# A change to a kernel

A Trainium2 kernel in raw Bass. Each change is traced through the code before it is run; then its result is given, and at the end why.

## The inputs

The reference program's inputs, by name, type and shape:

~~~text
L0_attn_a_x: float32 [1, 2048, 128]
L0_attn_a_W_qkv: float32 [128, 384]
L0_attn_a_q_scale: float32 [128]
L0_attn_a_k_scale: float32 [128]
L0_attn_a_W_out: float32 [128, 128]
L0_attn_b_key_w: float32 [128, 128]
L0_attn_b_key_b: float32 [128]
L0_attn_b_vq_w: float32 [256, 128]
L0_attn_b_out_w: float32 [128, 128]
L0_attn_b_out_b: float32 [128]
L0_ffn_W_r: float32 [128, 128]
L0_ffn_W_k: float32 [128, 128]
L0_ffn_W_v: float32 [128, 128]
L0_ffn_mu_r: float32 [128]
L0_ffn_mu_k: float32 [128]
L1_attn_a_Wq: float32 [128, 128]
L1_attn_a_Wk: float32 [128, 128]
L1_attn_a_Wv: float32 [128, 128]
L1_attn_a_Wo: float32 [128, 128]
L1_attn_a_gn_w: float32 [128]
L1_attn_a_gn_b: float32 [128]
L1_attn_b_Wq: float32 [128, 128]
L1_attn_b_Wk: float32 [128, 128]
L1_attn_b_Wv: float32 [128, 128]
L1_attn_b_Wo: float32 [128, 128]
L1_attn_b_gamma: float32 [128]
L1_attn_b_beta: float32 [128]
L1_attn_b_Wg1: float32 [128, 8]
L1_attn_b_Wg2: float32 [8, 128]
L1_ffn_gate_w: float32 [128, 8]
L1_ffn_w1: float32 [8, 128, 512]
L1_ffn_w2: float32 [8, 512, 128]
L1_ffn_w3: float32 [8, 128, 512]
~~~

## The kernel

This version passes the check below. Parts that the changes do not touch are left out, as marked.

~~~python
import concourse.bass as bass
from concourse import mybir
from contextlib import ExitStack
FP32 = mybir.dt.float32
BF16 = mybir.dt.bfloat16
FP16 = mybir.dt.float16
U32 = mybir.dt.uint32
ACT = mybir.ActivationFunctionType
ALU = mybir.AluOpType
AX = mybir.AxisListType
T = 2048
D = 128
H = 16
HD = D // H
P = 128
NT = T // P
CH = 512
NC = T // CH
TPC = CH // P
E = 8
F = 512
NF = F // P
TOP = 2
ST = TOP * NT + E - 1
PARTS = 3
PRODUCTS = [(0, 0), (1, 0), (2, 0), (0, 1), (1, 1), (0, 2)]
PAIRS = H // 2
MROW = len(PRODUCTS) * HD
KROWS = MROW + PARTS
ONE = 2.0 ** 15
WHOLE = 2.0 ** 11
GH = 4
NG = H // GH
NEG = -1.0e30
MASKED = -1.0e38
C_IDENT = 0
C_PICK = C_IDENT + P
C_HEAD = C_PICK + HD * P
C_RET = C_HEAD + P
# ... lines 40 to 47 stand in the diff
           ("rq", D), ("rk", D), ("rv", D), ("ro", D), ("lq", D), ("lk", D), ("lv", D), ("lo", D), ("lg1", HD),
           ("gate", E)]
VECTORS = ["key_b", "mu_r", "mu_k", "gn_w", "gn_b", "gamma", "beta"]
LOADS = 1 + len(WEIGHTS) + len(VECTORS)
def build(nc, io):
    ctx = ExitStack()
    with ctx:
        def sb(name, shape, dt=FP32):
            return ctx.enter_context(nc.sbuf_tensor(name, shape, dt))
        stage_sems = []
        def sem(name):
            stage_sems.append(nc.alloc_semaphore(name=name))
            return stage_sems[-1]
        def end_stage():
            with nc.Block() as block:
                @block.gpsimd
                def _(pool):
                    nc.clear_and_free_semaphores(stage_sems)
            stage_sems.clear()
        x = sb("x", [P, NT, D])
        xn = sb("xn", [P, NT, D])
# ... lines 69 to 75 stand in the diff
        w["lg2"] = sb("w_lg2", [HD, D])
        vec = sb("vec", [P, len(VECTORS)])
        col = {name: vec[:, i:i + 1] for i, name in enumerate(VECTORS)}
        out_bias = sb("out_bias", [P, D])
        w1 = sb("w1", [P, E, F])
        w3 = sb("w3", [P, E, F])
        w2 = sb("w2", [P, E, NF, D])
        stats = sb("stats", [P, 2 * NT, 6])
        small = sb("small", [P, 10, 2 * NT])
        neghalf = sb("neghalf", [P, NT])
        arena = sb("arena", [P, 24 * 1024 + 8])
        ps = ctx.enter_context(nc.psum_tensor("ps", [P, 8, CH], FP32))
        ident = cst[:, C_IDENT:C_IDENT + P]
        pick = cst[:, C_PICK:C_PICK + HD * P].rearrange("p (e m) -> p e m", e=HD)
        head_mean = cst[:, C_HEAD:C_HEAD + P]
# ... lines 91 to 98 stand in the diff
        moe_loaded = ctx.enter_context(nc.semaphore("moe_loaded"))
        class Chain:
            def __init__(self, eng, s):
                self.eng, self.s, self.n = eng, s, 0
            def __call__(self, ins):
                self.n += 1
                ins.then_inc(self.s, 1)
                self.eng.wait_ge(self.s, self.n)
        class Norm:
            def __init__(self, name, src, dst, n, eps, banks=(0, 1)):
                self.src, self.dst, self.n, self.eps, self.banks = src, dst, n, eps, banks
# ... lines 110 to 115 left out
            def vector(self, dve, after=lambda g: None):
# ... lines 117 to 129 left out
                for g in range(n // 4):
                    dve.wait_ge(self.rstd_ready, g + 1)
                    for t in range(4 * g, 4 * g + 4):
                        ins = nc.vector.tensor_scalar(self.dst[:, t, :], self.src[:, t, :], small[:, 0, t:t + 1],
# ... lines 134 to 141 left out
            def tensor(self, pe, groups=None):
                for g in groups or range(self.n // 4):
# ... lines 144 to 146 left out
                    for i in range(4):
                        ins = nc.tensor.transpose(ps[:, self.banks[g % 2], i * P:(i + 1) * P],
                                                  self.dst[:, 4 * g + i, :], ident)
# ... lines 150 to 155 left out
            for t in tiles:
                ins = nc.vector.bn_stats(stats[:, t, :], src[:, t, :])
            return ins
        def x_statistics(dve, added, c):
            if c >= 0:
                dve.wait_ge(added, c + 1)
# ... lines 162 to 236 stand in the diff
                    if sj == GH:
# ... lines 238 to 250 stand in the diff
            Qs, Ks = (arena[:, i * QK:(i + 1) * QK].bitcast(FP16).rearrange("p (n t) -> p n t", n=PAIRS) for i in (0, 1))
            at = 2 * QK
            parts = arena[:, at:at + 3 * 2 * CH].bitcast(FP16).rearrange("p (b s r t) -> p b s r t", b=2, s=2, r=PARTS)
            at += 3 * 2 * CH
            probs = arena[:, at:at + 2 * GH * CH].rearrange("p (b j q) -> p b j q", b=2, j=GH)
            rest = arena[:, at:at + 2 * 2 * CH].rearrange("p (b s t) -> p b s t", b=2, s=2)
            at += 2 * GH * CH
            osb = arena[:, at:at + 2 * CH].rearrange("p (b q) -> p b q", b=2)
# ... lines 259 to 261 left out
            with ExitStack() as mem:
                def own(name, shape, dt=FP32):
                    return mem.enter_context(nc.sbuf_tensor(name, shape, dt))
                rec = own("rec", [P, 2, TPC, GH])
                mpart = own("mpart", [P, GH, TPC, NC])
                negmax = own("negmax", [P, 2, GH, TPC])
                mwide = own("mwide", [P, GH, P // GH], FP16)
                mparts = mwide[:, :, 0:PARTS * TPC].rearrange("p j (r t) -> p j r t", r=PARTS)
                mrow = own("mrow", [P, P], FP16)
                ident16 = own("ident16", [P, P], FP16)
                srow = own("srow", [P, 2, D])
                scol = own("scol", [P, 2])
                smax = own("smax", [P, 2])
                srec = own("srec", [P, 2])
                spread = own("spread", [P, 2])
# ... lines 277 to 287 stand in the diff
                x_bias = sem("a_x_bias")
                x_normed = sem("a_x_normed")
                x_turned = sem("a_x_turned")
                x_out = sem("a_x_out")
                projected = sem("a_projected")
                qk_out = sem("a_qk_out")
# ... lines 294 to 307 left out
                with nc.Block() as block:
                    @block.sync
                    def _(sp):
                        for c in range(NC):
                            sp.dma_start(x[:, c * TPC:(c + 1) * TPC, :],
                                         io["x"].rearrange("a (t p) d -> p (a t) d", p=P)[:, c * TPC:(c + 1) * TPC, :]).then_inc(x_loaded[c], 16)
# ... lines 314 to 328 stand in the diff
                        sp.dma_start(out_bias[:], io["out_b"].rearrange("(a n) -> a n", a=1).to_broadcast([P, D])).then_inc(loaded, 16)
                        for i, name in enumerate(VECTORS):
                            sp.dma_start(vec[:, i:i + 1], io[name].rearrange("(n a) -> n a", a=1)).then_inc(loaded, 16)
                        def store(c):
                            row = PAIRS * CH
                            for s in (0, 1):
                                r = 0
                                for n in (3, 2, 1):
                                    for side in (0, 1):
                                        half = slice(side * P // 2, (side + 1) * P // 2)
                                        if s == 0:
# ... lines 340 to 355 stand in the diff
                            stack(c)
                        sp.wait_ge(loaded, 16 * LOADS)
                    @block.gpsimd
                    def _(pool):
                        def x_power(c):
                            pool.wait_ge(x_var, c + 1)
# ... lines 362 to 364 left out
                        def qk_power(c):
                            pool.wait_ge(qk_var, c + 1)
                            for s in (0, 1):
                                o = slice(s * TPC, (s + 1) * TPC)
# ... lines 369 to 375 left out
                        for half in vg:
                            nc.gpsimd.memset(half[:, :, :, HD:HD + 1], 1.0)
                            nc.gpsimd.memset(half[:, :, :, HD + 1:P // GH], 0.0)
                    @block.vector
                    def _(dve):
                        link = Chain(dve, link_sem)
                        def variance(st, sm, eps, half, ready):
# ... lines 383 to 388 left out
                            nc.vector.tensor_scalar(mean, mean, half, None, ALU.mult)
                            link(nc.vector.tensor_scalar(m2, m2, 1.0 / D, eps, ALU.mult, ALU.add))
                            nc.vector.scalar_tensor_tensor(out=var, in0=sq, scalar=0.25, in1=m2, op0=ALU.mult,
                                                           op1=ALU.add).then_inc(ready, 1)
# ... lines 393 to 424 left out
                        def scales():
                            dve.wait_ge(scales_loaded, 64)
                            link(nc.vector.scalar_tensor_tensor(out=srow[:], in0=srow[:], scalar=-1.0, in1=srow[:], op0=ALU.mult, op1=ALU.max))
                            link(nc.vector.tensor_reduce(out=smax[:], in_=srow[:], axis=AX.X, op=ALU.max))
# ... lines 429 to 431 left out
                            link(nc.vector.reciprocal(srec[:], smax[:]))
                            nc.vector.scalar_tensor_tensor(out=spread[:], in0=scol[:], scalar=WHOLE, in1=srec[:], op0=ALU.mult,
                                                           op1=ALU.mult).then_inc(scaled, 1)
                        nc.vector.memset(neghalf[:], -0.5)
                        nc.vector.memset(xt[:, 0:1], 0.0)
                        x_variance(0)
# ... lines 438 to 445 stand in the diff
                        qk_variance(0)
                        qk_variance(1)
                        qk_normalise(0)
                        qk_variance(2)
                        qk_normalise(1)
                        dve.wait_ge(scaled, 1)
# ... lines 452 to 463 left out
                    def _(pe):
                        def turn_x(c):
# ... lines 466 to 468 left out
                            for t in range(TPC):
                                ins = nc.tensor.transpose(ps[:, c % 2, t * P:(t + 1) * P], xn[:, c * TPC + t, :], ident)
# ... lines 471 to 481 left out
                        def turn_qk(c):
                            for s in (0, 1):
# ... lines 484 to 486 left out
                                for t in range(TPC):
                                    ins = nc.tensor.transpose(ps[:, 6 + s, t * P:(t + 1) * P], qk[:, c, s, t, :], ident)
# ... lines 489 to 504 left out
                    def _(act):
# ... lines 506 to 514 left out
                        def take_qkv(c):
                            for i in (0, 1):
                                act.wait_ge(projected, 2 * c + i + 1)
                                two = ps[:, 2 + 2 * i:4 + 2 * i, :]
                                t = slice(2 * i, 2 * i + 2)
# ... lines 520 to 556 left out
                STEPS = [(g, c) for c in range(NC) for g in (0, 1)] + [(g, c) for c in reversed(range(NC)) for g in (2, 3)]
                NS = len(STEPS)
                UNIT = [(k, kt, max(0, (kt - c * TPC) * P)) for k, (_, c) in enumerate(STEPS) for kt in range(TPC * (c + 1))]
                u0 = [next(u for u, unit in enumerate(UNIT) if unit[0] == k) for k in range(NS)] + [len(UNIT)]
                MAXIMA = [(k, t, n, kc, CH if kc < c else (t + 1) * P) for k, (_, c) in enumerate(STEPS)
                          for t in range(TPC) for n in (0, 1) for kc in range(c + 1)]
                m0 = [next(m for m, item in enumerate(MAXIMA) if item[0] == k) for k in range(NS)] + [len(MAXIMA)]
                PLAN = attention_order(STEPS, UNIT, u0, MAXIMA, m0)
                RING = {(p[0], p[1]): m for m, p in enumerate(p for p in PLAN if p[0] in ("max", "turn max", "turn values"))}
# ... lines 566 to 576 left out
                ST, O, RB = 3, 3, 4
                with nc.Block() as block:
                    @block.sync
                    def _(sp):
                        for k, (g, c) in enumerate(STEPS):
                            sp.wait_ge(ring_read, RING["turn max", k] + 1)
                            for j in range(GH):
                                row = 64 * (j % 2) + MROW
                                sp.dma_start(Qs[row:row + PARTS, 2 * g + j // 2, c * CH:(c + 1) * CH],
                                             mrow[j * P // GH:j * P // GH + PARTS * TPC, :]).then_inc(max_set, 16)
                            sp.wait_ge(max_set, 16 * GH * (k + 1))
                    @block.gpsimd
                    def _(pool):
                        n = 0
                        def link(ins):
                            nonlocal n
# ... lines 593 to 595 left out
                        for k in range(NS):
                            m, r1 = negmax[:, 0], negmax[:, 1]
                            pool.wait_ge(max_made, k + 1)
                            if k >= 1:
                                pool.wait_ge(ring_ready, RING["turn max", k - 1] + 1)
# ... lines 601 to 606 left out
                    def _(dve):
                        for what, n, *_ in PLAN:
                            if what not in ("max", "turn max", "turn values"):
                                continue
                            m = RING[what, n]
                            bank = RB + 2 * (m % 2)
                            dve.wait_ge(ring_ready, m + 1)
                            if what == "max":
                                k, t, pl, kc, width = MAXIMA[n]
                                nc.vector.tensor_reduce(out=mpart[:, 2 * pl:2 * pl + 2, t, kc], in_=ps[:, bank:bank + 2, 0:width],
                                                        axis=AX.X, op=ALU.max).then_inc(ring_read, 1)
                                if n + 1 == m0[k + 1]:
# ... lines 619 to 621 left out
                                    nc.vector.tensor_reduce(out=negmax[:, 0], in_=mpart[:, :, :, 0:kc + 1],
                                                            axis=AX.X, op=ALU.max, negate=True).then_inc(max_made, 1)
                                    dve.wait_ge(max_made, k + 1)
                            if what == "turn max":
                                if n >= 1:
                                    dve.wait_ge(max_set, 16 * GH * n)
                                nc.vector.tensor_copy(mrow[:], ps[:, bank, 0:P // 2].bitcast(FP16)).then_inc(ring_read, 1)
                            if what == "turn values":
                                g, c = STEPS[n]
                                o = ps[:, bank, :].rearrange("p (t j m) -> p t j m", t=TPC, j=GH)
                                nc.vector.reciprocal(rec[:, n % 2], o[:, :, :, HD]).then_inc(keep_link, 1)
                                dve.wait_ge(keep_link, n + 1)
                                nc.vector.tensor_tensor(
                                    ctxt[:, c * TPC:(c + 1) * TPC, g * GH * HD:(g + 1) * GH * HD].rearrange("p t (j d) -> p t j d", j=GH),
                                    o[:, :, :, 0:HD],
                                    rec[:, n % 2].rearrange("p t (j a) -> p t j a", a=1).to_broadcast([P, TPC, GH, HD]),
                                    ALU.mult).then_inc(ring_read, 1)
                    @block.tensor
                    def _(pe):
                        def free_slot(what, n):
                            m = RING[what, n]
                            if m >= 2:
                                pe.wait_ge(ring_read, m - 1)
# ... lines 645 to 650 stand in the diff
                            if n == m0[k]:
                                pe.wait_ge(stacked[c], 64)
                            bank = free_slot("max", n)
                            for side in (0, 1):
                                ins = nc.tensor.matmul(ps[:, bank + side, 0:width],
                                                       rows(Qs, side, 2 * g + pl, (c * TPC + t) * P, (c * TPC + t + 1) * P),
# ... lines 657 to 663 stand in the diff
                            g, c = STEPS[k]
                            n = GH * u + j
                            if kt == 0 and j == 0:
                                pe.wait_ge(max_set, 16 * GH * (k + 1))
                            if n >= ST:
                                pe.wait_ge(exp_done, n - ST + 1)
                            diagonal = kt >= c * TPC
# ... lines 671 to 677 stand in the diff
                            g, c = STEPS[k]
                            pe.wait_ge(exp_done, GH * (u + 1))
                            if kt == 0 and k >= 1:
                                pe.wait_ge(o_out, k)
                            for j in range(GH):
                                ins = nc.tensor.matmul(ps[32 * j:32 * j + 32, O, off:CH], vg[kt // (NT // 2)][:, kt % (NT // 2), g * GH + j, :],
                                                       probs[:, u % 2, j, off:CH], start=kt == 0, stop=u + 1 == u0[k + 1])
                            ins.then_inc(pv_done, 1)
                        for what, n, *j in PLAN:
                            if what == "max":
                                scores_for_max(n)
                            if what == "scores":
                                scores(n, j[0])
                            if what == "values":
                                values(n)
                            if what == "turn max":
                                pe.wait_ge(max_split, n + 1)
                                bank = free_slot(what, n)
                                nc.tensor.transpose(ps[:, bank, 0:P // 2].bitcast(FP16),
                                                    mwide[:].rearrange("p j m -> p (j m)"), ident16[:]).then_inc(ring_ready, 1)
                            if what == "turn values":
                                pe.wait_ge(o_out, n + 1)
                                bank = free_slot(what, n)
                                for t in range(TPC):
                                    ins = nc.tensor.transpose(ps[:, bank, t * P:(t + 1) * P], osb[:, n % 2, t * P:(t + 1) * P], ident)
                                ins.then_inc(ring_ready, 1)
                    @block.scalar
                    def _(act):
                        for what, n, *j in PLAN:
                            if what == "scores":
                                k, kt, off = UNIT[n]
                                if n >= 2 and j[0] == 0:
                                    act.wait_ge(pv_done, n - 1)
                                act.wait_ge(st_ready, GH * n + j[0] + 1)
                                nc.scalar.activation(probs[:, n % 2, j[0], off:CH], ps[:, (GH * n + j[0]) % ST, off:CH],
                                                     ACT.Exp, scale=exp_scale[:, 0:1]).then_inc(exp_done, 1)
                            if what == "values":
                                k = UNIT[n][0]
                                if n + 1 == u0[k + 1]:
                                    act.wait_ge(pv_done, n + 1)
                                    if k >= 2:
                                        act.wait_ge(ring_ready, RING["turn values", k - 2] + 1)
                                    nc.scalar.copy(osb[:, k % 2, :], ps[:, O, :]).then_inc(o_out, 1)
                project_out("a_out", ctxt, w["wout"], None)
        def project_out(name, src, weight, source_norm):
            turned = sem(name + "_turned")
            copied = sem(name + "_copied")
            product = sem(name + "_product")
            added = sem(name + "_added")
            with nc.Block() as block:
                @block.sync
                def _(sp):
                    sp.dma_start(w1[:], io["w1"].rearrange("e h f -> h e f")).then_inc(moe_loaded, 16)
                    sp.dma_start(w3[:], io["w3"].rearrange("e h f -> h e f")).then_inc(moe_loaded, 16)
                    sp.dma_start(w2[:], io["w2"].rearrange("e (t f) h -> f e t h", f=P)).then_inc(moe_loaded, 16)
                @block.tensor
                def _(pe):
                    def turn(g):
                        if g >= 2:
                            pe.wait_ge(copied, g - 1)
                        for t in range(TPC):
                            ins = nc.tensor.transpose(ps[:, g % 2, t * P:(t + 1) * P], src[:, g * TPC + t, :], ident)
                        ins.then_inc(turned, 1)
                    turn(0)
                    turn(1)
                    for g in range(NC):
# ... lines 744 to 749 left out
                        ins.then_inc(product, 1)
                        if g + 2 < NC:
                            turn(g + 2)
# ... lines 753 to 758 left out
                def _(dve):
                    for g in range(NC):
                        x_statistics(dve, added, g - 1)
                        dve.wait_ge(product, g + 1)
# ... lines 763 to 765 left out
        def channel_mix(name):
            xr = arena[:, 0:T]
            xk = arena[:, T:2 * T]
            diff = arena[:, 2 * T:3 * T]
            rk = arena[:, 3 * T:4 * T]
            ka = arena[:, 4 * T:5 * T]
            r = arena[:, 5 * T:6 * T]
            rv = arena[:, 6 * T:7 * T]
# ... lines 774 to 784 left out
            with nc.Block() as block:
                @block.vector
                def _(dve):
                    norm.vector(dve)
                    for c in range(NC):
                        o = slice(c * CH, (c + 1) * CH)
# ... lines 791 to 795 left out
                    for c in range(NC):
                        o = slice(c * CH, (c + 1) * CH)
# ... lines 798 to 813 left out
                def _(act):
                    norm.scalar(act)
                    for c in range(NC):
                        o = slice(c * CH, (c + 1) * CH)
# ... lines 818 to 849 left out
        def linear_attention(name, kind):
            wq, wk, wv = {"gated": ("hq", "hk", "hv"), "retention": ("rq", "rk", "rv"), "lightning": ("lq", "lk", "lv")}[kind]
            at = [0]
            def take(words):
                at[0] += words
                return arena[:, at[0] - words:at[0]]
# ... lines 856 to 866 left out
            y = take(T)
            gate = take(T)
# ... lines 869 to 873 left out
            v_dram = nc.dram_tensor(name + "_v", [NC, P, CH], FP32, kind="Internal").ap()
# ... lines 875 to 898 left out
            if kind == "gated":
# ... lines 900 to 902 left out
            with nc.Block() as block:
                @block.gpsimd
                def _(pool):
                    norm.gpsimd(pool)
                    wvT = w[wv][:].rearrange("p (h e) -> p h e", e=HD)
                    if kind == "gated":
# ... lines 909 to 926 left out
                def y_statistics(dve, c):
                    dve.wait_ge(sum_out, c + 1)
                    if kind == "lightning":
# ... lines 930 to 933 left out
                def _(dve):
                    norm.vector(dve)
                    def update(n):
# ... lines 937 to 940 left out
                        elif kind == "lightning":
# ... lines 942 to 981 left out
                def _(act):
# ... lines 983 to 1007 left out
                    for n in range(NC * HD):
# ... lines 1009 to 1015 left out
                        if e == 1 and c + 1 < NC:
# ... lines 1017 to 1019 left out
                            nc.scalar.activation(v_full[:, c % 2, :], ps[:, 0, :],
                                                 ACT.Silu if kind == "lightning" else ACT.Copy).then_inc(v_full_out, 1)
# ... lines 1022 to 1093 left out
                def _(sp):
# ... lines 1095 to 1098 left out
                    for c in range(1, NC):
                        sp.wait_ge(v_full_out, c)
                        sp.dma_start(v_dram[c], v_full[:, (c - 1) % 2, :]).then_inc(v_stored, 16)
                        sp.wait_ge(v_stored, 16 * c)
                        for n in (n for n in by_dma if n // HD == c):
                            m = by_dma.index(n)
                            if m >= VB:
                                sp.wait_ge(upd_ready, by_dma[m - VB] + 1)
# ... lines 1107 to 1112 left out
        def retention_out(name, y, z):
# ... lines 1114 to 1125 left out
            product = sem(name + "_gn_product")
            added = sem(name + "_gn_added")
            with nc.Block() as block:
                @block.vector
                def _(dve):
# ... lines 1131 to 1144 left out
                    for c in range(NC):
                        x_statistics(dve, added, c - 1)
                        dve.wait_ge(product, c + 1)
# ... lines 1148 to 1161 left out
                def _(pe):
# ... lines 1163 to 1166 left out
                    for c in range(NC):
# ... lines 1168 to 1173 left out
                        ins.then_inc(product, 1)
        def lightning_out(name, y, gate):
# ... lines 1176 to 1178 left out
            product = sem(name + "_product")
            added = sem(name + "_added")
            with nc.Block() as block:
                @block.vector
                def _(dve):
# ... lines 1184 to 1188 left out
                    for c in range(NC):
                        x_statistics(dve, added, c - 1)
                        dve.wait_ge(product, c + 1)
# ... lines 1192 to 1208 left out
                def _(pe):
                    norm.tensor(pe)
                    for c in range(NC):
# ... lines 1212 to 1217 left out
                        ins.then_inc(product, 1)
        def experts(name, token_rows, result_rows, last):
            at = [0]
# ... lines 1221 to 1269 left out
            with nc.Block() as block:
                @block.vector
                def _(dve):
                    nc.vector.memset(ones, 1.0)
                    nc.vector.memset(ones8, 1.0)
                    nc.vector.tensor_scalar(before, cst[:, C_QMASK:C_QMASK + P], 0.0, None, ALU.is_lt)
                    nc.vector.tensor_scalar(spare_row, count[:, 0:ST], float(P), row_number, ALU.mult, ALU.add)
# ... lines 1277 to 1281 left out
                    link(nc.vector.tensor_scalar(spare_row, spare_row, float(TOP * T + 1), None, ALU.add))
# ... lines 1283 to 1286 left out
                    def first_max(src, m, onehot):
                        link(nc.vector.tensor_reduce(out=m[:, :, 0], in_=src, axis=AX.X, op=ALU.max))
                        link(nc.vector.tensor_tensor(eq, src, wide(m), ALU.is_equal))
                        link(nc.vector.tensor_tensor(eq, eq, per_expert(rank), ALU.mult))
                        link(nc.vector.tensor_reduce(out=mx[:, :, 0], in_=eq, axis=AX.X, op=ALU.max))
                        link(nc.vector.tensor_tensor(onehot, eq, wide(mx), ALU.is_equal))
                    def multiplier(k, src, m, s):
# ... lines 1294 to 1300 left out
                        link(nc.vector.tensor_reduce(out=s[:, :, 0], in_=ex, axis=AX.X, op=ALU.add))
# ... lines 1302 to 1319 left out
                    link(nc.vector.tensor_reduce(out=tiles, in_=over, axis=AX.X, op=ALU.add))
# ... lines 1321 to 1327 left out
                    link(nc.vector.tensor_reduce(out=spot[:, 0, :], in_=t0, axis=AX.X, op=ALU.add))
                    link(nc.vector.tensor_tensor(t0, oh2, place, ALU.mult))
                    link(nc.vector.tensor_reduce(out=spot[:, 1, :], in_=t0, axis=AX.X, op=ALU.add))
# ... lines 1331 to 1339 left out
                    link(nc.vector.tensor_tensor(hit, same_for_all(count[:, 0:ST], KT), per_token(tile_of, KT, ST), ALU.is_equal))
                    nc.vector.tensor_scalar(who[:, :, 1, :], hit, row_up, None, ALU.mult)
                    nc.vector.scalar_tensor_tensor(out=who[:, :, 0, :], in0=per_token(count[:, 0:KT], KT, ST), scalar=float(P), in1=hit,
                                                   op0=ALU.mult, op1=ALU.mult).then_inc(who_ready, 1)
                    PIECES = 4
                    for i in range(PIECES):
                        n = slice(i * KT // PIECES, (i + 1) * KT // PIECES)
                        nc.vector.tensor_tensor(seats[:, n, :], same_for_all(count, KT // PIECES),
                                                per_token(seat_of[:, n], KT // PIECES, P), ALU.is_equal).then_inc(seats_ready, 1)
                    link(nc.vector.tensor_tensor(passed, count[:, 0:ST].rearrange("p (s a) -> p s a", a=1).to_broadcast([P, ST, E]),
                                                 tiles_upto.rearrange("p (a e) -> p a e", a=1).to_broadcast([P, ST, E]), ALU.is_ge))
                    link(nc.vector.tensor_reduce(out=expert_f, in_=passed, axis=AX.X, op=ALU.add))
                    nc.vector.tensor_scalar(expert_of, expert_f, float(E - 1), None, ALU.min).then_inc(expert_known, 1)
                    dve.wait_ge(holders_found, 1)
                    link(nc.vector.tensor_reduce(out=holder, in_=ps[:, 6, 0:2 * ST].rearrange("p (h s) -> p s h", h=2), axis=AX.X, op=ALU.add))
                    link(nc.vector.tensor_scalar(second, holder, T + 0.5, -float(T), ALU.is_gt, ALU.mult))
# ... lines 1356 to 1366 left out
                    for i in range(ST + 2):
                        if i + 1 < ST:
                            take_turned(i + 1)
                        if i < ST:
# ... lines 1371 to 1383 left out
                    for g in range(NC):
                        dve.wait_ge(y_back[g], 16 * TOP)
                        chunk = slice(g * TPC, (g + 1) * TPC)
# ... lines 1387 to 1397 left out
                def _(pool):
# ... lines 1399 to 1402 left out
                    def gather(s):
                        nc.gpsimd.indirect_dma_start(
                            out=xs[:, s, :], out_offset=None, in_=token_rows,
                            in_offset=bass.IndirectOffsetOnAxis(ap=gather_row[:, s:s + 1], axis=0)).then_inc(gathered[s % AHEAD], 16)
# ... lines 1407 to 1411 left out
                    for s in range(ST):
                        pool.wait_ge(y_ready, s + 1)
                        nc.gpsimd.indirect_dma_start(
                            out=result_rows, out_offset=bass.IndirectOffsetOnAxis(ap=result_row[:, s:s + 1], axis=0),
                            in_=y[:, s % YB, :], in_offset=None).then_inc(y_stored[s % YB], 16)
                        if s + AHEAD < ST:
                            gather(s + AHEAD)
                @block.sync
                def _(sp):
                    for g in range(NC):
                        sp.wait_ge(norm.normed, g + 1)
                        sp.dma_start(token_rows[g * CH:(g + 1) * CH, :].rearrange("(t p) d -> p t d", p=P),
                                     xnt[:, g * TPC:(g + 1) * TPC, :]).then_inc(stored_tokens, 16)
                    for b in range(YB):
                        sp.wait_ge(y_stored[b], 16 * len(range(b, ST, YB)))
                    for g in range(NC):
                        for k in range(TOP):
                            r = k * T + g * CH
                            sp.dma_start(back[:, k, g * TPC:(g + 1) * TPC, :],
                                         result_rows[r:r + CH, :].rearrange("(t p) d -> p t d", p=P)).then_inc(y_back[g], 16)
                    if last:
                        for g in range(NC):
                            sp.wait_ge(x_added, 2 * (g + 1))
                            t = slice(g * TPC, (g + 1) * TPC)
                            sp.dma_start(io["out"].rearrange("a (t p) d -> p (a t) d", p=P)[:, t, :], x[:, t, :]).then_inc(x_stored, 16)
                        sp.wait_ge(x_stored, 16 * NC)
                @block.scalar
                def _(act):
                    norm.scalar(act)
                    for i in range(ST + 1):
                        if i < ST:
# ... lines 1443 to 1462 left out
                def _(pe):
# ... lines 1464 to 1470 left out
                    for t in range(TPC):
                        ins = nc.tensor.transpose(ps[:, 3, t * P:(t + 1) * P], logitsT[:, t * P:(t + 1) * P], ident)
# ... lines 1473 to 1478 left out
                    for n in range(KT):
                        if n % (KT // 4) == 0:
                            pe.wait_ge(seats_ready, n // (KT // 4) + 1)
                        ins = nc.tensor.matmul(ps[:, 6, 0:2 * ST], seats[:, n, :], who[:, n].rearrange("p h s -> p (h s)"),
# ... lines 1483 to 1488 left out
                    def turn_x(s):
# ... lines 1490 to 1492 left out
                        nc.tensor.transpose(ps[:, 6, 0:P], xs[:, s, :], ident).then_inc(x_turned, 1)
                    turn_x(0)
                    for i in range(ST + 2):
                        if i < ST:
# ... lines 1497 to 1504 left out
                        if 0 <= s < ST:
# ... lines 1506 to 1508 left out
                            for f in range(NF):
                                ins = nc.tensor.transpose(ps[:, 4 + s % 2, f * P:(f + 1) * P], hid[:, s % 2, f * P:(f + 1) * P], ident)
                            ins.then_inc(hid_turned, 1)
                        if i + 1 < ST:
# ... lines 1513 to 1532 left out
def constants():
    import numpy as np
    c = np.zeros((P, C_F32), np.float32)
    c[:, C_IDENT:C_IDENT + P] = np.eye(P)
    ch = np.arange(P)
    for e in range(HD):
        c[ch, C_PICK + e * P + ch // HD * HD + e] = 1.0
    c[:, C_HEAD:C_HEAD + P] = (ch[:, None] // HD == ch[None, :] // HD) / HD
    h = ch // HD
    c[:, C_RET] = 1.0 - 2.0 ** (-5.0 - h * (8.0 / H))
    start = 2.0 ** (-2.0 ** (-(np.log2(H) - 3)))
    slope = np.array([start * start ** i for i in range(H)], np.float32) * np.float32(1.0 + 1e-05)
# ... lines 1545 to 1554 stand in the diff
    from concourse.bass_utils import run_bass_kernel_spmd
    a = {k: np.asarray(v) for k, v in inputs.items()}
# ... lines 1557 to 1566 stand in the diff
        "rq": a["L1_attn_a_Wq"].T, "rk": a["L1_attn_a_Wk"].T, "rv": a["L1_attn_a_Wv"].T, "ro": a["L1_attn_a_Wo"].T,
        "lq": a["L1_attn_b_Wq"], "lk": a["L1_attn_b_Wk"], "lv": a["L1_attn_b_Wv"], "lo": a["L1_attn_b_Wo"],
        "lg1": a["L1_attn_b_Wg1"], "lg2": a["L1_attn_b_Wg2"], "gate": a["L1_ffn_gate_w"],
        "out_b": a["L0_attn_b_out_b"], "w1": a["L1_ffn_w1"], "w2": a["L1_ffn_w2"], "w3": a["L1_ffn_w3"],
        "q_scale": a["L0_attn_a_q_scale"][turned], "k_scale": a["L0_attn_a_k_scale"][turned], "key_b": a["L0_attn_b_key_b"],
        "mu_r": a["L0_ffn_mu_r"], "mu_k": a["L0_ffn_mu_k"], "gn_w": a["L1_attn_a_gn_w"], "gn_b": a["L1_attn_a_gn_b"],
# ... lines 1573 to 1575 left out
    arrays, io = {}, {}
    for name, v in given.items():
        v = np.ascontiguousarray(v)
        arrays["in_" + name] = v
        io[name] = nc.dram_tensor("in_" + name, v.shape, mybir.dt.from_np(v.dtype), kind="ExternalInput").ap()
    io["out"] = nc.dram_tensor("out_x", (1, T, D), FP32, kind="ExternalOutput").ap()
    build(nc, io)
    r = run_bass_kernel_spmd(nc, [arrays], core_ids=[0])
    return r.results[0]["out_x"]
~~~

## The check

Each version is built for the chip and then run in the instruction-level simulator with its race detector on. The run must end, and the outputs must be finite and agree with the reference within bounds. A version can fail by a data race, a semaphore race, a deadlock, NaN or inf, wrong values, a read of memory that it has not written, or a refusal by the build. The simulator fills memory that was never written with NaN and refuses most reads of bytes that still belong to an earlier tile.

## Change 1, to the kernel above

~~~diff
--- before.py
+++ after.py
@@ -40,8 +40,7 @@
 C_LT = C_RET + 1
 C_RANK = C_LT + 1
 C_QMASK = C_RANK + E
-C_KMASK = C_QMASK + P
-C_COUNT = C_KMASK + P
+C_COUNT = C_QMASK + P
 C_PART = C_COUNT + P
 C_F32 = C_PART + 1
 WEIGHTS = [("qkv", 3 * D), ("wout", D), ("wr", D), ("wk", D), ("wv", D), ("hk", D), ("hv", D), ("hq", D), ("ho", D),
@@ -69,7 +68,7 @@
         xt = sb("xt", [P, 1 + T])
         xT = xt[:, 1:1 + T]
         cst = sb("cst", [P, C_F32])
-        cstb = sb("cstb", [P, 3 * P], BF16)
+        cstb = sb("cstb", [P, 5 * P], BF16)
         w = {}
         for name, width in WEIGHTS:
             w[name] = sb("w_" + name, [P, width])
@@ -91,8 +90,8 @@
         rank = cst[:, C_RANK:C_RANK + E]
         count = cst[:, C_COUNT:C_PART]
         row_number = cst[:, C_PART:C_PART + 1]
-        identb, qmask, kmask = (cstb[:, i * P:(i + 1) * P] for i in range(3))
-        stacks = [nc.dram_tensor(name, [NC, 2, KROWS, PAIRS * CH], FP16, kind="Internal").ap() for name in ("q_stack", "k_stack")]
+        masks = [(cstb[:, 320 * i:320 * i + P], cstb[:, 320 * i + P:320 * i + 2 * P], cstb[:, 320 * i + 2 * P:320 * (i + 1)]) for i in (0, 1)]
+        stacks = [nc.dram_tensor(name, [NC, 2, MROW, PAIRS * CH], FP16, kind="Internal").ap() for name in ("q_stack", "k_stack")]
         tokens = [nc.dram_tensor(f"tokens{i}", [T, D], FP32, kind="Internal").ap() for i in range(2)]
         results = [nc.dram_tensor(f"results{i}", [(TOP * NT + ST) * P, D], FP32, kind="Internal").ap() for i in range(2)]
         loaded = ctx.enter_context(nc.semaphore("loaded"))
@@ -162,75 +161,76 @@
                 statistics(range(c * TPC, (c + 1) * TPC), x)
         def attention_order(STEPS, UNIT, u0, MAXIMA, m0):
             NS, NU, NM = len(STEPS), len(UNIT), len(MAXIMA)
+            LATENCY, SWITCH, MASK = 0.17, 0.06, 0.12
             plan = []
-            pe, dve, act = 0.0, 0.0, 0.0
+            pe, dve, act, slots = 0.0, 0.0, 0.0, 0
+            row, slot, whole = [0.0, 0.0], [0.0, 0.0], False
             given, su, sj, pv, tm, tv = 0, 0, 0, 0, 0, 0
-            slot = [0.0, 0.0]
-            slots = 0
-            exp_end, pv_end, split_end, set_end, o_end, reduced = [], [], [], [], [], []
-            LATENCY = 0.2
+            exp_end, pv_end, split_end, set_end, o_end = [], [], [], [], []
+            def product(side, columns, diagonal):
+                nonlocal pe
+                start = max(pe, row[side])
+                pe = start + 0.01
+                row[side] = start + columns / 2400 + 0.005 + MASK * diagonal
             while pv < NU or tv < NS:
-                can = []
+                can = {}
                 free = slot[slots % 2]
                 if given < NM:
-                    k = MAXIMA[given][0]
-                    ahead = k - UNIT[min(pv, NU - 1)][0]
-                    if ahead <= 2:
-                        can.append((free, 1, "max"))
+                    can["max"] = (free, dve - 0.72)
                 if tm < len(split_end):
-                    can.append((max(free, split_end[tm]), 0, "turn max"))
+                    can["turn max"] = (max(free, split_end[tm]), -1e9)
                 if tv < len(o_end):
-                    can.append((max(free, o_end[tv]), 0, "turn values"))
-                if su < NU and UNIT[su][0] < len(set_end):
+                    can["turn values"] = (max(free, o_end[tv]), pe + 1.0)
+                if su < NU and UNIT[su][0] < len(set_end) and su - pv < 2:
                     n = GH * su + sj
-                    at = set_end[UNIT[su][0]]
-                    if n >= 3:
-                        at = max(at, exp_end[n - 3] + 0.05)
-                    if su - pv < 2:
-                        can.append((at, 3, "scores"))
+                    can["scores"] = (max(set_end[UNIT[su][0]], exp_end[n - 3] + 0.06 if n >= 3 else 0.0), act - 1.37)
                 if pv < NU and len(exp_end) >= GH * (pv + 1):
                     k = UNIT[pv][0]
-                    at = exp_end[GH * pv + GH - 1] + 0.1
+                    at = exp_end[GH * pv + GH - 1] + 0.06
                     if pv == u0[k] and k >= 1:
                         at = max(at, o_end[k - 1])
-                    can.append((at, 2, "values"))
-                ready = [c for c in can if c[0] <= pe]
-                at, _, what = min(ready, key=lambda c: c[1]) if ready else min(can)
-                pe = max(pe, at)
+                    can["values"] = (at, act + 0.6 * (GH * (pv + 2) - len(exp_end)) - 1.7)
+                ready = [w for w in can if can[w][0] <= pe]
+                what = min(ready, key=lambda w: can[w][1]) if ready else min(can, key=lambda w: can[w])
+                pe = max(pe, can[what][0])
+                if what in ("max", "scores") and whole:
+                    pe += SWITCH
+                    row, whole = [pe, pe], False
+                if what in ("turn max", "turn values", "values") and not whole:
+                    pe, whole = max(pe, *row) + SWITCH, True
                 if what == "max":
-                    k, t, pl, kc, width = MAXIMA[given]
-                    diagonal = kc == STEPS[k][1]
-                    pe += width / 2400 + 0.04 + 0.2 * diagonal
-                    dve = max(dve, pe + LATENCY) + 2 * width / 960 + 0.06
-                    slot[slots % 2] = dve
-                    slots += 1
+                    k, t, n, kc, width = MAXIMA[given]
+                    for side in (0, 1):
+                        product(side, width, kc == STEPS[k][1])
+                    dve = max(dve, max(row) + LATENCY) + 0.166 + 0.0019 * width
+                    slot[slots % 2] = dve + 0.06
                     plan.append((what, given))
                     given += 1
                     if given == m0[k + 1]:
-                        dve += 0.2
-                        split_end.append(dve + 1.5)
+                        dve += 0.25
+                        split_end.append(dve + 1.7)
                 if what == "turn max":
-                    pe += 0.1
+                    pe += 0.12
                     dve = max(dve, pe + LATENCY) + 0.2
-                    slot[slots % 2] = dve
-                    slots += 1
-                    set_end.append(dve + 3.0)
+                    slot[slots % 2] = dve + 0.06
+                    set_end.append(dve + 2.6)
                     plan.append((what, tm))
                     tm += 1
                 if what == "turn values":
                     pe += 1.0
                     dve = max(dve, pe + LATENCY) + 0.6
-                    slot[slots % 2] = dve
-                    slots += 1
+                    slot[slots % 2] = dve + 0.06
                     plan.append((what, tv))
                     tv += 1
+                if what in ("max", "turn max", "turn values"):
+                    slots += 1
                 if what == "scores":
                     k, kt, off = UNIT[su]
-                    pe += (CH - off) / 2400 * 0.8 + 0.02 + 0.1 * (kt >= STEPS[k][1] * TPC)
-                    start = max(act, pe + LATENCY)
+                    product(sj % 2, CH - off, kt >= STEPS[k][1] * TPC)
+                    start = max(act, row[sj % 2] + LATENCY)
                     if sj == 0 and su >= 2:
                         start = max(start, pv_end[su - 2])
-                    act = start + (CH - off) / 960 + 0.03
+                    act = start + 0.227 + 0.00075 * (CH - off)
                     exp_end.append(act)
                     plan.append((what, su, sj))
                     sj += 1
@@ -238,13 +238,13 @@
                         su, sj = su + 1, 0
                 if what == "values":
                     k, _, off = UNIT[pv]
-                    pe += (CH - off) / 500 + 0.1
-                    pv_end.append(pe + 0.1)
+                    pe += (CH - off) / 500 + 0.02
+                    pv_end.append(pe + 0.2)
                     plan.append((what, pv))
                     pv += 1
                     if pv == u0[k + 1]:
-                        act = max(act, pe + LATENCY) + 0.6
-                        o_end.append(act)
+                        act = max(act, pe + LATENCY) + 0.5
+                        o_end.append(act + 0.06)
             return plan
         def softmax_attention():
             QK = PAIRS * T // 2
@@ -277,11 +277,13 @@
                 exp_scale = own("exp_scale", [P, 1])
                 qsmall = own("qsmall", [P, 7, NC, 2 * TPC])
                 xstats = own("xstats", [P, NT, 6])
+                masks32 = own("masks32", [P, 5 * P])
                 x_loaded = [sem(f"x_loaded{c}") for c in range(NC)]
+                masks_loaded = sem("a_masks_loaded")
                 qkv_loaded = sem("a_qkv_loaded")
                 tables_loaded = sem("a_tables_loaded")
                 scales_loaded = sem("a_scales_loaded")
-                extra_stored = sem("a_extra_stored")
+                extra_loaded = sem("a_extra_loaded")
                 link_sem = sem("a_link")
                 x_var = sem("a_x_var")
                 x_rstd = sem("a_x_rstd")
@@ -314,15 +316,14 @@
                             if c == 0:
                                 sp.dma_start(cst[:], io["cst"]).then_inc(tables_loaded, 16)
                                 sp.dma_start(w["qkv"][:], io["qkv"]).then_inc(qkv_loaded, 16)
+                        sp.dma_start(masks32[:], io["masks"]).then_inc(masks_loaded, 16)
                         for i, name in enumerate(("q_scale", "k_scale")):
                             sp.dma_start(srow[:, i, :], io[name].rearrange("(a n) -> a n", a=1).to_broadcast([P, D])).then_inc(scales_loaded, 16)
                             sp.dma_start(scol[:, i:i + 1], io[name].rearrange("(n a) -> n a", a=1)).then_inc(scales_loaded, 16)
-                        for i in (0, 1):
-                            sp.dma_start(
-                                bass.AP(tensor=stacks[i].tensor, offset=MROW * PAIRS * CH,
-                                        ap=[[KROWS * PAIRS * CH, 2 * NC], [1, PARTS * PAIRS * CH]]),
-                                bass.AP(tensor=io["extra"].tensor, offset=i * PARTS * PAIRS * CH,
-                                        ap=[[0, 2 * NC], [1, PARTS * PAIRS * CH]])).then_inc(extra_stored, 16)
+                        for i, stack_of in enumerate((Qs, Ks)):
+                            for side in (0, 1):
+                                row = 64 * side + MROW
+                                sp.dma_start(stack_of[row:row + PARTS].rearrange("r n t -> r (n t)"), io["extra"][i]).then_inc(extra_loaded, 16)
                         for name, _ in WEIGHTS[1:]:
                             sp.dma_start(w[name][:], io[name]).then_inc(loaded, 16)
                         sp.dma_start(w["lg2"][:], io["lg2"]).then_inc(loaded, 16)
@@ -340,16 +341,16 @@
                                             src = parts[half, c % 2, s, 0:n, :]
                                         else:
                                             src = parts[half, c % 2, s, 3 - n:4 - n, :].to_broadcast([P // 2, n, CH])
-                                        sp.dma_start(bass.AP(tensor=stacks[s].tensor, offset=((c * 2 + side) * KROWS + r * HD) * row,
+                                        sp.dma_start(bass.AP(tensor=stacks[s].tensor, offset=((c * 2 + side) * MROW + r * HD) * row,
                                                              ap=[[CH, P // 2], [HD * row, n], [1, CH]]), src).then_inc(stored[c], 16)
                                     r += n
                         def stack(c):
                             sp.wait_ge(stored[c], 16 * 12)
                             for side in (0, 1):
                                 for dst, src in ((Qs, stacks[0]), (Ks, stacks[1])):
-                                    sp.dma_start(dst[64 * side:64 * side + KROWS, :, c * CH:(c + 1) * CH],
+                                    sp.dma_start(dst[64 * side:64 * side + MROW, :, c * CH:(c + 1) * CH],
                                                  src[c, side].rearrange("r (n t) -> r n t", n=PAIRS)).then_inc(stacked[c], 16)
-                        sp.wait_ge(extra_stored, 32)
+                        sp.wait_ge(extra_loaded, 64)
                         for c in range(NC):
                             sp.wait_ge(low, 2 * (c + 1))
                             store(c)
@@ -438,8 +439,8 @@
                         x_variance(1)
                         dve.wait_ge(tables_loaded, 16)
                         nc.vector.tensor_copy(ident16[:], ident)
-                        nc.vector.tensor_copy(identb, ident)
-                        nc.vector.tensor_copy(cstb[:, P:3 * P], cst[:, C_QMASK:C_QMASK + 2 * P])
+                        dve.wait_ge(masks_loaded, 16)
+                        nc.vector.tensor_copy(cstb[:], masks32[:])
                         x_variance(2)
                         x_variance(3)
                         scales()
@@ -645,6 +646,11 @@
                             return RB + 2 * (m % 2)
                         def rows(stack, side, pair, a, z):
                             return stack[64 * side:64 * side + KROWS, pair, a:z]
+                        def add_mask(which, side, out):
+                            half = slice(64 * side, 64 * side + 64)
+                            left, right, table = masks[which]
+                            nc.tensor.matmul(out[:, 0:64], left[half], table[half], start=False, stop=False)
+                            return nc.tensor.matmul(out[:, 64:P], right[half], table[half], start=False, stop=True)
                         def scores_for_max(n):
                             k, t, pl, kc, width = MAXIMA[n]
                             g, c = STEPS[k]
@@ -657,7 +663,7 @@
                                                        rows(Ks, side, 2 * g + pl, kc * CH, kc * CH + width), start=True, stop=kc < c)
                             if kc == c:
                                 for side in (0, 1):
-                                    ins = nc.tensor.matmul(ps[:, bank + side, width - P:width], identb, qmask, start=False, stop=True)
+                                    ins = add_mask(0, side, ps[:, bank + side, width - P:width])
                             ins.then_inc(ring_ready, 1)
                         def scores(u, j):
                             k, kt, off = UNIT[u]
@@ -671,7 +677,7 @@
                             ins = nc.tensor.matmul(ps[:, n % ST, off:CH], rows(Ks, j % 2, 2 * g + j // 2, kt * P, (kt + 1) * P),
                                                    rows(Qs, j % 2, 2 * g + j // 2, c * CH + off, (c + 1) * CH), start=True, stop=not diagonal)
                             if diagonal:
-                                ins = nc.tensor.matmul(ps[:, n % ST, off:off + P], identb, kmask, start=False, stop=True)
+                                ins = add_mask(1, j % 2, ps[:, n % ST, off:off + P])
                             ins.then_inc(st_ready, 1)
                         def values(u):
                             k, kt, off = UNIT[u]
@@ -1545,10 +1551,24 @@
     c[:, C_LT] = np.exp(-slope.astype(np.float64))[h]
     c[:, C_RANK:C_RANK + E] = E - np.arange(E)
     c[:, C_QMASK:C_QMASK + P] = np.where(ch[None, :] > ch[:, None], MASKED, 0.0)
-    c[:, C_KMASK:C_KMASK + P] = np.where(ch[:, None] > ch[None, :], MASKED, 0.0)
     c[:, C_COUNT:C_PART] = np.arange(C_PART - C_COUNT)
     c[:, C_PART] = ch
     return c
+def mask_tables():
+    import numpy as np
+    n = np.arange(64)
+    m = np.zeros((2, 64, 320), np.float32)
+    m[0, n[:63], n[:63]] = 1.0
+    m[0, n[:63], P + 64 + n[:63]] = 1.0
+    m[0, 63, P:P + 64] = 1.0
+    m[0, :, 2 * P:] = np.where(n[None, :] > n[:, None], MASKED, 0.0)
+    m[0, 63, 2 * P:] = MASKED
+    m[1, n[1:], n[1:]] = 1.0
+    m[1, 0, 64:P] = 1.0
+    m[1, n[1:], P + 64 + n[1:]] = 1.0
+    m[1, :, 2 * P:] = np.where(n[:, None] > n[None, :], MASKED, 0.0)
+    m[1, 0, 2 * P:] = MASKED
+    return np.tile(np.concatenate([m[0], m[1]], axis=1), (2, 1))
 def kernel(**inputs):
     import numpy as np
     import concourse.bacc as bacc
@@ -1557,10 +1577,10 @@
     vq = a["L0_attn_b_vq_w"]
     turned = np.array([(2 * pair + side) * HD + d for side in range(2) for d in range(HD) for pair in range(PAIRS)])
     order = np.concatenate([turned, D + turned, np.arange(2 * D, 3 * D)])
-    extra = np.zeros((2, PARTS * PAIRS * CH), np.float16)
+    extra = np.zeros((2, PARTS, PAIRS * T), np.float16)
     extra[1] = ONE
     given = {
-        "x": a["L0_attn_a_x"], "cst": constants(), "extra": extra,
+        "x": a["L0_attn_a_x"], "cst": constants(), "extra": extra, "masks": mask_tables(),
         "qkv": a["L0_attn_a_W_qkv"][:, order], "wout": a["L0_attn_a_W_out"],
         "wr": a["L0_ffn_W_r"].T, "wk": a["L0_ffn_W_k"].T, "wv": a["L0_ffn_W_v"].T,
         "hk": a["L0_attn_b_key_w"].T, "hv": vq[:D].T, "hq": vq[D:].T, "ho": a["L0_attn_b_out_w"].T,
~~~

### Trace

Step 1, the diff by hunk.
- Constants: `C_KMASK` goes; `C_COUNT` moves to `C_QMASK + P`; `cst` shrinks by 128 words.
- `cstb` grows from 3P to 5P bf16; `masks` replaces `identb, qmask, kmask`; `stacks` loses its three extra rows (MROW = 48 instead of KROWS = 51).
- `attention_order`: new cost model and selection keys; the `ahead <= 2` bound on "max" goes.
- New `masks32` [128, 640] fp32, new semaphores `masks_loaded` and `extra_loaded`.
- Sync queue: masks load, four direct `extra` loads into Qs and Ks, new stack strides, a wait for 64.
- Vector: one copy into `cstb` after a new wait.
- Tensor: `add_mask` with two 64-row matmuls in place of one 128-row matmul.
- Host: `mask_tables()`, `extra` as [2, 3, PAIRS * T].

Step 2, mask slices. For i = 0 the slices are 0:128, 128:256, 256:320; for i = 1 they are 320:448, 448:576, 576:640. 5P = 640. The host concatenates two [64, 320] blocks to [64, 640] and tiles to [128, 640], so both halves hold the same tables. Sizes agree.

Step 3, are the mask values right? Table 0: output partition is the query, column the key. For columns 0:64, queries 0 to 62 select table row q, masked where column > q. Query 63 has no one in `left`, as row 63's ones are at `P:P + 64`, which is `right`; it gets 0, and key > 63 does not occur there. Queries 64 and up get 0. For columns 64:128, queries 0 to 63 select row 63, all MASKED; query 64+n selects row n; query 127 gets 0. That is key > query.
Table 1: partition is the key. `left`: key 0 gets 0, keys 1 to 63 select row n, masked where n > column; keys 64 to 127 select row 0, all MASKED. `right`: keys 0 to 64 get 0, key 64+n selects row n. Correct too. Every output entry is selected at most once, so -1e38 is not doubled and stays finite in bf16.

Step 4, operand legality and row tiles. `left[half]` is 64 partitions by 128, `table[half]` 64 by 64, both starting at 0 or 64; the output is 128 partitions by 64 columns. The score matmul for the same side starts at partition `64 * side` with 51 rows. Could two row tiles meet in one PSUM bank, which the Trainium skill's PSUM page makes an error? In max, side 0 writes `bank` and side 1 `bank + 1`, masks included. In scores, n and j have equal parity, so bank n % 3 is next written by n + 3 from the other side, but `pe.wait_ge(exp_done, n - ST + 1)` orders that behind the exp of n. No meeting.

Step 5, accumulation. The score has start=True and covers all 128 partitions of its columns; both masks have start=False and fall inside those columns: width-P to width, or off to off+P. Bits are set, so they add. The increment sits on the last mask; the Trainium skill's TensorE page says matmuls complete in program order even across tiles. The first mask's stop=False has no effect on trn2 by the PSUM page.

Step 6, who writes `cstb` first? Sync loads `masks32` with +16; vector waits `masks_loaded` 16 and copies all 640 columns. The tensor engine reads in the following block, as it did with the old masks. `ident16` is still copied after `tables_loaded`.

Step 7, extra rows. Qs[48:51] and [112:115], merged to [3, 16384]; the source `io["extra"][i]` is [3, 16384] since PAIRS * T = 16384, fp16 on both sides. Rows are 32 KiB contiguous. Four loads give 64, matching the wait. Stack loads cover rows 0 to 47 and 64 to 111: disjoint. Order to the reader: sync passes 64 before issuing any stack load, and the tensor engine waits `stacked[c]` 64 from those, so the extra data has landed. The later write of mrow into Qs is on the sync queue behind the same wait.

Step 8, does the early extra load hit arena bytes used otherwise in the first block? parts, probs and osb start at word 16384, past Qs and Ks. Lines 259 to 261 are left out; however, `stack(c)` already wrote across Qs and Ks for c = 0 while later chunks were in work, so the printed lines show no other user.

Step 9, DRAM stacks. Offset ((2c + side) * 48 + 8r) * 4096, r reaching 5, fills 48 rows; `src[c, side]` reads 48 rows. Twelve stores against `16 * 12`.

Step 10, space. Permanent tensors sum to about 192,492 bytes per partition, the stage's own tensors to about 6,180 with masks32's 2,560. About 198.7 KB against about 208 KiB: about 14,000 bytes are left.

Step 11, the plan without `ahead <= 2`. Could max run so far ahead that negmax, mwide or mrow jam? If all maxima of step k+2 preceded turn max k, the pool's wait for `RING["turn max", k - 1]` could close a cycle. The smallest step (c = 0) has eight maxima with modelled vector time 2 * (0.41 + 0.65 + 0.90 + 1.14), about 6.2; turn max is available 1.7 after the reduction with key -1e9, so it lands inside the next step. mrow is held by `max_set, 16 * GH * n`. The guard on negmax lies in left-out lines 619 to 621. No cycle visible.

Step 12, can "turn values" starve? Its key is `pe + 1.0`, max's is `dve - 0.72`, and both need the same slot. Scalar, at the end of step k, waits for turn values k-2, which the planner does not model; if that item stood after `values(u0[k + 1])`, the tensor engine would wait on o_out for ever. After an undelayed 512-wide max, dve - pe is about 1.53, or 1.65 on the diagonal, so max usually wins.
Turn values wins when dve exceeds pe + 1.72. That can happen after a step's last max (dve + 0.25, about 1.9), or when the engine idles: then `min(can)` ties on the slot time and compares with the old, lagging pe. With the slot 0.8 away, dve is near pe + 1.9, so turn values is taken. The allowance is about two steps, 15 to 25 or more modelled microseconds, with many slot releases inside. Starvation that long looks unlikely but is not excluded by hand.

Step 13, other plan invariants. `su - pv < 2` keeps the probs double buffer; values follow all four exps; ring parity follows `slots`, raised for all three ring items. `nonlocal pe` is legal, and the loop ends only with all values and turns planned.

Step 14, weighing. No certain fault was found. The riskiest new access is the direct load of extra rows into Qs and Ks, closed by `sp.wait_ge(extra_loaded, 64)` ahead of the stacks. The remaining risk is a deadlock from a delayed turn values. The forecast is a pass.

Verdict before the run: it passes the check (chance of passing: 80 in 100).

### Result

The version deadlocked.

~~~text
DeadlockException: Deadlock detected!
simulate(): machine quiescent with 13 timeline(s) still parked — deadlock:
  Core 0: ACT waits for PE, PE waits for ACT.
  Core 0: ACT is stuck at I-7052 (TensorCopy, kernel.py:726): a_ring_ready (Sem138) is 286 and must be >= 343. PE I-4846 (Matmult, kernel.py:653) would add 1, but comes 12 instructions after I-4831, where PE is stuck; 65 more instructions would add to it.
  Core 0: PE is stuck at I-4831 (Matmult, kernel.py:677): a_exp_done (Sem145) is 451 and must be >= 452. ACT I-7054 (Activation, kernel.py:718) would add 1, but comes 1 instruction after I-7052, where ACT is stuck; 188 more instructions would add to it.
  Core 0: DVE is stuck at I-1584 (Tensor
~~~

## Trying a fix

Step 12 found it. exp_done 451 puts ACT at `values(111)`, the end of step 9, waiting for turn values 7. Its count, 343 of 352 ring items, shows max winning nearly throughout. The plan must place turn values k-2 before step k's last values.

~~~diff
--- before.py
+++ after.py
@@ -181,9 +181,9 @@
                     can["turn max"] = (max(free, split_end[tm]), -1e9)
                 if tv < len(o_end):
-                    can["turn values"] = (max(free, o_end[tv]), pe + 1.0)
+                    can["turn values"] = (max(free, o_end[tv]), pe + 1.0 if len(o_end) - tv < 2 else -1e9)
                 if su < NU and UNIT[su][0] < len(set_end) and su - pv < 2:
                     n = GH * su + sj
                     can["scores"] = (max(set_end[UNIT[su][0]], exp_end[n - 3] + 0.06 if n >= 3 else 0.0), act - 1.37)
-                if pv < NU and len(exp_end) >= GH * (pv + 1):
+                if pv < NU and len(exp_end) >= GH * (pv + 1) and (pv + 1 < u0[UNIT[pv][0] + 1] or len(o_end) - tv < 2):
                     k = UNIT[pv][0]
                     at = exp_end[GH * pv + GH - 1] + 0.06
~~~

Before step k's last values, `len(o_end)` is k, so the new condition demands tv of at least k-1, which means turn values k-2 is already planned. When values is withheld, turn values is always a candidate and its key of -1e9 beats max, so the planner cannot run dry. Ring parity and space stay as they were. The remaining risk is a fault behind the deadlock, such as the left-out guard on `negmax` or the new masks; a pass is likely. Chance of passing: 88 in 100.

The patched version passed the check.

The run confirms that a step's last `values` withheld while `len(o_end) - tv` is 2 or more, with turn values then at -1e9, ends the deadlock; the patched version was not run on a chip. Neither of the two changed conditions was tested alone. "The plan must place" is too strong: turn values k-2 may follow step k's last values if no PE item between them needs ACT past the copy. The patch cures it, giving up some freedom to delay that turn.

## Why change 1 failed

The deciding rule is in the code: PE must reach turn values k-2 before any item that needs ACT past step k's copy, and neither the passing kernel's planner nor change 1's models that wait. In the passing kernel turn values had key 0, which only turn max shared, so the two came first among ready items. A chip would hang too: PE and ACT wait on semaphores that nothing else raises.

The trace in hindsight. Step 12 found the cycle through the held copy, then dismissed it: "Starvation that long looks unlikely". It also named only one wait where PE can stop, `o_out`: in this run PE stops earlier, at `exp_done` in the scores of unit 113, before it reaches the `o_out` wait for the held copy. It assumed that "many slot releases" would each give turn values a chance. With vector as the bottleneck, the next free slot is the previous reduction's end plus 0.06, so after a 512-wide max `dve` is only about 1.08 past it. If PE is busy when the slot frees, `dve - 0.72` is at most about `pe + 0.36`, below `pe + 1.0`, and max wins.

The step-end case also fails: adding 0.25 gives about 1.33, short of 1.72, because the "about 1.9" ignored that the slot must be free. The idle tie needs PE idle some 0.64 before the slot frees, while scores and values usually fill it.

Step 14's forecast of a pass treated a fixed plan as chance; the planner is deterministic. Step 11's "No cycle visible" covered turn max only. The patched version keeps the new masks and extra rows and passes.

To carry over. When a planner's priorities for in-order engine queues are rewritten, list every wait the engines execute and check that the new plan can meet each, by a condition in the planner or by a test of the finished plan; a wait met only because an item used to have first priority must be checked under the new keys.
